# Two graph attention layers over 3125 nodes and 53125 edges

A Trainium2 kernel in raw Bass, and a series of changes to it. Each change is traced through the code, then its result is given.

Raw per-engine streams run two attention layers over 416 edge tiles and 25 node blocks, arranged as 440 tile-block visits in 28 groups of 16, with the last group holding only two quarters of four visits. `run_groups` issues groups 0 to 3, then a hardware loop over groups 4 to 24, then the tail, and buffers such as `G` and `S` rotate over three slots. GPSIMD gathers table rows by indirect DMA, ScalarE builds one-hot matrices and exponentials, VectorE does scores, running maxima and the sums in `acc`, and TensorE does the transposes and matmuls through eight PSUM banks. Between the layers the node features are normalised and projected to queries, keys and values. Order between engines rests on explicit semaphores; the loop semaphores are shared by both layers, with layer 1 counting from a base equal to layer 0's total.

## The inputs

The reference program's inputs, by name, type and shape:

~~~text
x: float32 [3125, 128]
src: int32 [53125]
dst: int32 [53125]
edge_attr_32: float32 [53125, 32]
L0_gnn_W: float32 [128, 128]
L0_gnn_att: float32 [256]
L0_gnn_bias: float32 [128]
L1_gnn_Wq: float32 [128, 128]
L1_gnn_bq: float32 [128]
L1_gnn_Wk: float32 [128, 128]
L1_gnn_bk: float32 [128]
L1_gnn_Wv: float32 [128, 128]
L1_gnn_bv: float32 [128]
L1_gnn_We: float32 [32, 8]
L1_gnn_be: float32 [8]
L1_gnn_Wo: float32 [128, 128]
L1_gnn_bo: float32 [128]
L1_gnn_gamma: float32 [128]
L1_gnn_beta: float32 [128]
~~~

## The kernel

This version passes the check below. Parts that the changes do not touch are left out, as marked.

~~~python
from contextlib import ExitStack
import concourse.bass as bass
from concourse import mybir
F32 = mybir.dt.float32
BF16 = mybir.dt.bfloat16
I32 = mybir.dt.int32
ALU = mybir.AluOpType
ACT = mybir.ActivationFunctionType
AX = mybir.AxisListType
NODES, EDGES, F, ED, H = 3125, 53125, 128, 32, 8
DH = F // H
P = 128
BN = 125
BLOCKS = NODES // BN
TILES = -(-EDGES // P)
FULL = EDGES // P
REST = EDGES - FULL * P
GV = P // H
GROUPS = -(-(TILES + BLOCKS - 1) // GV)
VISITS = GROUPS * GV
USED = TILES + BLOCKS - 1
LASTQ = -(-(USED - (GROUPS - 1) * GV) // (P // 32))
QUARTERS = 4 * (GROUPS - 1) + LASTQ
SUMMED = QUARTERS * 4
UNROLL = 3
QV = 4
VP = 112
VK = VISITS // VP
GK = VP // GV
SLOT = DH + 2
W0 = F + H
W1 = 2 * F
ROW = 2 * P + 2
ATTR_C = 16
AG = -(-TILES // ATTR_C)
PAD_DST = 4000
BIG = float(2 ** 100)
LOW = -BIG
SLOPE = 0.2
CHUNKS = [(s, min(3, BLOCKS - s)) for s in range(0, BLOCKS, 3)]
PAIRS = -(-BLOCKS // 2)
FOURS = -(-BLOCKS // 4)
NORM_CHUNKS = 3
FAR = 10000.0
X_PARTS = [(0, 1), (1, 3), (3, 6), (6, len(CHUNKS))]
class Signal:
    def __init__(self, s, base):
        self.s, self.base = s, base
def gnn_kernel(nc, x, src, dst, edge_attr, w0, att, bias0, wq, bq, wk, bk, wv, bv, we, be, wo, bo, gamma,
               beta, out):
    ctx = ExitStack()
    def sb(name, shape, dt=F32):
        return ctx.enter_context(nc.sbuf_tensor(name, shape, dt))
    def sem(name):
        return ctx.enter_context(nc.semaphore(name))
    def wait(eng, s, value):
        if not isinstance(value, int) or value > 0:
            if isinstance(s, Signal):
                eng.wait_ge(s.s, s.base + value)
            else:
                eng.wait_ge(s, value)
    with ctx:
        edge_rows = nc.dram_tensor("edge_rows", (TILES + 1, ROW), I32, kind="Internal").ap()
        bias_rows = nc.dram_tensor("bias_rows", (TILES + 1, P * H), F32, kind="Internal").ap()
        attr_tail = nc.dram_tensor("attr_tail", (AG * ATTR_C, ED), F32, kind="Internal").ap()
        table0 = nc.dram_tensor("table0", (NODES, W0), F32, kind="Internal").ap()
        table1 = nc.dram_tensor("table1", (NODES, W1), F32, kind="Internal").ap()
# ... lines 68 to 78 left out
        G = sb("G", [P, UNROLL, GV, W1])
# ... lines 80 to 89 left out
        S = sb("S", [P, UNROLL, GV, BN])
        ST_ = sb("ST", [P, GV, P])
        ST = ST_[0:BN, :, :]
        ST_b = ST_[0:BN, :, :].rearrange("p v e -> p (v e)").bitcast(BF16)[:, 0:GV * P].rearrange("p (v e) -> p v e", v=GV)
        PV = sb("PV", [P, GV, H, SLOT])
# ... lines 95 to 119 left out
            (P, (2, 3 * BN), F32), (VP, (GK, GV * H), F32)))
        nst_, rows_f = views(PV[:, :, :, :].rearrange("p v h k -> p (v h k)"), 0, (
            (BN, (6, BLOCKS * H), F32), (VP, (VK, ROW), F32)))
        nst = nst_.rearrange("p k (b h) -> p k b h", h=H)
        pen = sb("pen", [P, GROUPS, P + 1], BF16)
        pcur = sb("pcur", [P, UNROLL, P + 1], BF16)
        idx_all = sb("idx_all", [P, VISITS], I32)
        lid = sb("lid", [P, VISITS])
        first_lid = sb("first_lid", [H, GROUPS])
        raw = sb("raw", [P, GV, H])
        sc = sb("sc", [P, GV, H])
        es = sb("es", [P, 2, GV, H])
        esT = sb("esT", [P, P])
        smax = sb("smax", [P, P])
        FR = sb("FR", [P, 2, P])
        RH = sb("RH", [P, 2, GV])
        D = sb("D", [H, UNROLL, 2, GV + 1])
        CCM = sb("CCM", [P, 2, GV])
        CC = sb("CC", [P, 2])
        FF = sb("FF", [P, P])
        MM = sb("MM", [P, P])
        DD = sb("DD", [P, 2, P])
        EP = sb("EP", [P, 2, P])
        PS = sb("PS", [P, P])
        DF = sb("DF", [H, 2])
        R8 = sb("R8", [H, H])
        OHF = sb("OHF", [H, BN])
        AL = sb("AL", [BN, H])
# ... lines 148 to 161 left out
        FL = sb("FL", [TILES // QV, 2, QV])
# ... lines 163 to 168 left out
        WA = sb("WA", [P, F + 2 * H])
# ... lines 170 to 178 left out
        bank = [ctx.enter_context(nc.psum_tensor(f"bank{i}", [P, 512], F32)) for i in range(8)]
# ... lines 180 to 189 left out
        s_rows = sem("rows_in")
        s_const = sem("constants")
        s_pool = sem("pool_done")
        s_v = sem("vector_done")
        s_fl, s_cuts = sem("tiles_below"), sem("tiles_below_summed")
        s_tidx, s_rowsf, s_vlid = sem("tile_index"), sem("rows_as_float"), sem("visit_ids")
        s_vt, s_vte = sem("visit_transposes"), sem("visit_copies")
        s_pent, s_pene = sem("pen_spread"), sem("pen_copied")
        s_penfree = sem("pen_bank_free")
        s_idx0 = sem("first_indices")
        s_watt, s_wps, s_wc = sem("att_blocks"), sem("weights_products"), sem("weights_ready")
        s_tab = [sem("table0_out"), sem("table1_out")]
        s_ebout, s_ebin, s_ebt, s_ebe = sem("bias_rows_out"), sem("bias_rows_in"), sem("bias_transposed"), sem("bias_copied")
        s_ebfin = sem("bias_complete")
        s_out = sem("out_written")
        s_kvb, s_qmm, s_q, s_gain, s_res = (sem(n) for n in (
            "keys_values_complete", "queries_projected", "queries_complete", "gain_applied", "result"))
        NODE_SEMS = ("halves", "xc", "std", "inverse", "scales", "hn", "hT_ps", "hT", "feat", "feat_out", "feat_done")
        LOOP_SEMS = dict(S_ready=QUARTERS, distances=QUARTERS, t_done=QUARTERS, st_ready=QUARTERS, expanded=QUARTERS, qk_done=0,
                         score_parts=GROUPS, scores_ready=GROUPS, es_ready=GROUPS, scoreT=GROUPS, esT_ready=GROUPS,
                         smax_ready=GROUPS, edge_scans=2 * GROUPS, rh_ready=GROUPS, hop1=GROUPS, x_done=GROUPS,
                         carry=GROUPS, u_done=GROUPS, hop2=GROUPS, cc_mul=GROUPS, cc_done=GROUPS, f_done=GROUPS,
                         m_done=GROUPS, dd_ready=2 * GROUPS, p_ready=GROUPS, ps_ready=GROUPS, pT=GROUPS, pcols=GROUPS,
                         pv_ready=QUARTERS, mm_done=SUMMED, acc_added=SUMMED, df=2 * GROUPS, r8_ready=GROUPS,
                         ohf_ready=GROUPS, al_mm=GROUPS, al_ready=GROUPS, rescaled=GROUPS,
                         pcur_ready=GROUPS)
        loop_sem = {k: sem(k) for k in LOOP_SEMS}
        class Layer:
            def __init__(self, n):
                self.sem = {k: sem(f"{k}_{n}") for k in NODE_SEMS} | loop_sem
                self.base = {k: (n == 1) * v for k, v in LOOP_SEMS.items()}
            def __getitem__(self, k):
                return Signal(self.sem[k], self.base.get(k, 0))
        L = [Layer(0), Layer(1)]
# ... lines 224 to 226 left out
        NODE_SEMS = NODE_SEMS[:6]
        F_ = Layer("f")
        block = ctx.enter_context(nc.Block())
        def quarters(g):
            return 0 if g < 0 or g >= GROUPS else LASTQ if g == GROUPS - 1 else 4
        def gathered(n, u, j, i):
            rounds = sum(j < quarters(g) for g in range(u, GROUPS, UNROLL))
            return 16 * QV * (i + 1 + n * rounds)
        def node_bank(k):
            return (ex + ms)[k % 4]
        def run_groups(eng, step, behind=2):
            for g in range(UNROLL + 1):
                step(g, g % UNROLL, g // UNROLL, quarters(g), g > 0, quarters(g - 2))
            rounds = (GROUPS - 1) // UNROLL - 1
            with eng.Fori(1, rounds) as i:
                for k in range(UNROLL):
                    step(UNROLL * i + (1 + k), (1 + k) % UNROLL, i + (1 + k) // UNROLL, 4, True, 4)
            for g in range(UNROLL * rounds + 1, GROUPS + behind):
                step(g, g % UNROLL, g // UNROLL, quarters(g), g <= GROUPS, quarters(g - 2))
        def has_attr(g, new):
            return new > 0 and not (isinstance(g, int) and g >= AG)
        def attr_done(q):
            return min(q + 1, AG) if isinstance(q, int) else q + 1
        @block.sync
        def _(sp):
            x_v = x.rearrange("(b p) f -> p b f", p=BN)
            def load_x(k):
                b0, b1 = CHUNKS[X_PARTS[k][0]][0], sum(CHUNKS[X_PARTS[k][1] - 1])
                sp.dma_start(xs[:, b0:b1, :], x_v[:, b0:b1, :]).then_inc(s_x[k], 16)
            a = 96 * QV * P
# ... lines 257 to 265 left out
            sp.dma_start(Wo[:, :], wo).then_inc(s_w, 16)
            sp.wait_ge(s_v, 1)
            for c in range(QV):
                sp.dma_start(WeBD[ED * c:ED * c + ED, c, :], we).then_inc(s_w, 16)
            for k, b in enumerate((bias0, bq, bk, bv, bo, gamma, beta)):
                sp.dma_start(rowv[:, k, :], b.rearrange("(a f) -> a f", a=1).to_broadcast([BN, F])).then_inc(s_w, 16)
            sp.dma_start(be_r[:, :], be.rearrange("(a f) -> a f", a=1).to_broadcast([P, H])).then_inc(s_w, 16)
            m = EDGES - 127 * TILES
            sp.dma_start(attr_tail[0:m, :], edge_attr[127 * TILES:EDGES, :]).then_inc(s_tail, 16)
            sp.dma_start(attr_tail[m:AG * ATTR_C, :], ones[0:AG * ATTR_C - m, 0:ED]).then_inc(s_tail, 16)
            sp.wait_ge(s_acc0, 1)
            sp.dma_start(bias_rows[TILES:TILES + 1, :], acc[0:1, :, :].rearrange("p b f -> p (b f)")[:, 0:P * H]).then_inc(s_bz, 16)
            table0_v = table0.rearrange("(b p) f -> p b f", p=BN)
            for n, (b0, nb) in enumerate(CHUNKS):
                wait(sp, L[0]["feat_out"], n + 1)
                sp.dma_start(table0_v[:, b0:b0 + nb, :], h0[:, b0:b0 + nb, :]).then_inc(s_tab[0], 16)
            sp.wait_ge(s_tail, 32)
            sp.wait_ge(s_penfree, -(-GROUPS // 3))
            def step(g, u, i, new, mid, old):
                if not has_attr(g, new):
                    return
                wait(sp, a_T, g - UNROLL + 1)
                to = attr_in[:, u, :]
                for lo, hi in ((0, 112), (112, 127)):
                    sp.dma_start(to[lo:hi, :],
                                 bass.AP(tensor=edge_attr.tensor, offset=lo * TILES * ED + g * (ATTR_C * ED),
                                         ap=[[TILES * ED, hi - lo], [1, ATTR_C * ED]])).then_inc(s_attr[u], 16)
                sp.dma_start(to[127:128, :], bass.AP(tensor=attr_tail.tensor, offset=g * (ATTR_C * ED),
                                                     ap=[[ATTR_C * ED, 1], [1, ATTR_C * ED]])).then_inc(s_attr[u], 16)
            run_groups(sp, step, behind=0)
            sp.wait_ge(a_out, AG)
# ... lines 297 to 299 left out
            for n, (b0, nb) in enumerate(CHUNKS):
                wait(sp, s_kvb, -(-(b0 + nb) // 2))
                sp.dma_start(table1_v[:, b0:b0 + nb, :], kv[:, b0:b0 + nb, :]).then_inc(s_tab[1], 16)
            out_v = out.rearrange("(b p) f -> p b f", p=BN)
            for n, (b0, nb) in enumerate(CHUNKS):
                sp.wait_ge(s_res, n + 1)
                sp.dma_start(out_v[:, b0:b0 + nb, :], work[:, b0:b0 + nb, :]).then_inc(s_out, 16)
            sp.wait_ge(s_out, 16 * len(CHUNKS))
            sp.wait_ge(s_tab[0], 16 * len(CHUNKS))
            sp.wait_ge(s_tab[1], 16 * len(CHUNKS))
            sp.wait_ge(s_ebout, 16)
            sp.wait_ge(s_er, 160)
            sp.wait_ge(s_bz, 16)
        @block.gpsimd
        def _(pool):
            n = [0]
            Rep4 = Rep.rearrange("p r (v h) -> p r v h", h=H)
            def then(ins):
                n[0] += 1
                ins.then_inc(s_pool, 1)
                pool.wait_ge(s_pool, n[0])
# ... lines 321 to 353 left out
            for k in range(VK):
                pool.indirect_dma_start(rows_i[:, k, :], None, edge_rows,
                                        bass.IndirectOffsetOnAxis(ap=tidx[:, k:k + 1], axis=0)).then_inc(s_rows, 16)
            pool.memset(acc[:, :, :], 0.0).then_inc(s_acc0, 1)
            def gathers(n, table, w):
                s = L[n]
                for g in range(GROUPS):
                    u = g % UNROLL
                    for j in range(quarters(g)):
                        if n == 1 and g == UNROLL - 1 and j == 0:
                            pool.wait_ge(s_ebt, VK * H)
                        wait(pool, s["pv_ready"], 4 * (g - UNROLL) + j + 1)
                        for v in range(QV * j, QV * j + QV):
                            pool.indirect_dma_start(
                                G[:, u, v, 0:w], None, table,
                                bass.IndirectOffsetOnAxis(ap=idx_all[:, g * GV + v:g * GV + v + 1], axis=0)
                            ).then_inc(s_gath[u][j], 16)
            pool.wait_ge(s_idx0, 1)
            pool.wait_ge(s_tab[0], 16 * len(CHUNKS))
            gathers(0, table0, W0)
            pool.wait_ge(s_ebout, 16)
            pool.wait_ge(s_bz, 16)
            wait(pool, L[0]["pv_ready"], 4 * (GROUPS - 1))
            for k in range(VK):
                pool.indirect_dma_start(bias_v[:, k, :, :].rearrange("p e h -> p (e h)"), None, bias_rows,
                                        bass.IndirectOffsetOnAxis(ap=tidx[:, k:k + 1], axis=0)).then_inc(s_ebin, 16)
            pool.wait_ge(s_tab[1], 16 * len(CHUNKS))
            gathers(1, table1, W1)
        @block.scalar
        def _(act):
            act.dma_start(w0n[:, :], w0).then_inc(s_w0, 16)
            for k in range(2):
                act.dma_start(attc[:, k:k + 1], att.rearrange("(t p a) -> t p a", p=P, a=1)[k]).then_inc(s_w0, 16)
            act.dma_start(edge_rows[0:FULL, 0:P], src[0:FULL * P].rearrange("(t c) -> t c", c=P)).then_inc(s_er, 16)
            act.dma_start(edge_rows[1:FULL, P:ROW],
                          bass.AP(tensor=dst.tensor, offset=P - 1, ap=[[P, FULL - 1], [1, P + 2]])).then_inc(s_er, 16)
            act.wait_ge(s_const, 1)
            act.dma_start(edge_rows[0:1, P + 1:ROW], dst[0:P + 1].rearrange("(a c) -> a c", a=1)).then_inc(s_er, 16)
# ... lines 392 to 401 left out
            act.wait_ge(s_wps, 2)
            act.activation(WA[:, 0:F], sm[:, 0:F], ACT.Copy).then_inc(s_wc, 1)
            act.activation(WA[:, F:F + 2 * H], sm[:, F:F + 2 * H], ACT.Copy).then_inc(s_wc, 1)
            def spread(s, c):
                wait(act, s["xc"], c + 1)
                b0, nb = CHUNKS[c]
                act.activation(st[:, 4, b0:b0 + nb], mv[:, b0:b0 + nb, 1], ACT.Sqrt, bias=eps[:, 0:1]).then_inc(s.sem["std"], 1)
            def normalised(s, c, to, source, func):
                wait(act, s["scales"], c + 1)
                b0, nb = CHUNKS[c]
                for b in range(b0, b0 + nb):
                    last = act.activation(to[:, b, :], source[:, b, :], func, bias=st[:, 1, b:b + 1], scale=st[:, 5, b:b + 1])
                last.then_inc(s.sem["hn"], 1)
            def features0(n):
                b0, nb = CHUNKS[n]
                wait(act, L[0]["feat"], n + 1)
                got = ex[n % 2][0:BN, 0:nb * (F + 2 * H)].rearrange("p (b f) -> p b f", b=nb)
                act.activation(h0[:, b0:b0 + nb, :], got[:, :, 0:W0], ACT.Copy).then_inc(L[0].sem["feat_out"], 1)
                act.activation(nd[:, b0:b0 + nb, 0:H], got[:, :, W0:W0 + H], ACT.Copy).then_inc(L[0].sem["feat_done"], 1)
            for k in range(len(CHUNKS) + 3):
                if k < len(CHUNKS):
                    spread(L[0], k)
                if 0 <= k - 1 < len(CHUNKS):
                    normalised(L[0], k - 1, hn, xs, ACT.Relu)
                if 0 <= k - 3:
                    features0(k - 3)
            act.wait_ge(s_vt, 2)
            act.activation(idx_all[:, 0:VISITS], tp[0][:, 0:VISITS], ACT.Copy).then_inc(s_vte, 1)
            act.activation(lid[:, :], tp[1][:, 0:VISITS], ACT.Copy).then_inc(s_vte, 1)
            act.wait_ge(s_vte, 2)
            act.sem_inc(s_idx0, 1)
            act.wait_ge(s_vt, 3)
            for k, w in enumerate((H * SLOT, F, 3 * 2 * H)):
                act.activation(offs[k], ex[0][0:1, 0:VISITS], ACT.Copy, scale=float(w)).then_inc(s_vte, 1)
            act.wait_ge(s_vt, 4)
            for k in range(2):
                to = chain_pen[:, k, :].rearrange("p (g v) -> p g v", v=GV)
                act.activation(to[:, :, ::-1] if k else to, bank[4 + k][0:H, 0:VISITS].rearrange("p (g v) -> p g v", v=GV),
                               ACT.Copy, scale=BIG).then_inc(s_vte, 1)
            act.wait_ge(s_vt, 5)
            act.activation(first_lid[:, :], sm[0:H, 256:256 + GROUPS], ACT.Copy).then_inc(s_vte, 1)
            for c in range(-(-GROUPS // 3)):
                ng = min(3, GROUPS - 3 * c)
                act.wait_ge(s_pent, c + 1)
                wait(act, s_penfree, c - 1)
                act.activation(prod[:, c % 2, 0:ng * (P + 2)], ms[c % 2][:, 0:ng * (P + 2)], ACT.Copy,
                               scale=BIG).then_inc(s_pene, 1)
            def layer(n):
                s = L[n]
                pen_f = pen[:, :, :].rearrange("p g e -> p (g e)")
                def evac(g, j):
                    wait(act, s["t_done"], 4 * g + j + 1)
                    wait(act, s["expanded"], 4 * (g - 1) + j + 1)
                    act.activation((ST if n else ST_b)[:, QV * j:QV * j + QV, :],
                                   tp[j % 2][0:BN, :].rearrange("p (v e) -> p v e", v=QV), ACT.Copy).then_inc(s.sem["st_ready"], 1)
                def one_hot(g, u, j):
                    wait(act, s["mm_done"], GV * (g - UNROLL + 1))
                    for v in range(QV * j, QV * j + QV):
                        last = act.activation(S[:, u, v, :], iota_n[:, 0:BN], ACT.Abs,
                                              bias=lid[:, bass.ds(g * GV + v, 1)], scale=-1.0)
                    last.then_inc(s.sem["distances"], 1)
                    wait(act, s["distances"], 4 * g + j + 1)
                    act.activation(S[:, u, QV * j:QV * j + QV, :], S[:, u, QV * j:QV * j + QV, :], ACT.Relu,
                                   bias=ones[:, 0:1], scale=-1.0).then_inc(s.sem["S_ready"], 1)
                def step(g, u, i, new, mid, old):
                    q = g - 1
                    k = 2 - n
                    if new:
                        one_hot(g, u, 0)
                    if mid and n == 0:
                        wait(act, s["scoreT"], q + 1)
                        wait(act, s["dd_ready"], 2 * q)
                        act.activation(esT[:, :], sT[:, P:2 * P], ACT.Copy).then_inc(s.sem["esT_ready"], 1)
                    if new:
                        for j in range(new):
                            if j + 1 < new:
                                one_hot(g, u, j + 1)
                            evac(g, j)
                    if mid:
                        wait(act, s["dd_ready"], k * (q + 1))
                        wait(act, s["pT"], q)
                        act.activation(EP[:, 0:k, :], DD[:, 0:k, :], ACT.Exp).then_inc(s.sem["p_ready"], 1)
                    if new:
                        if n == 0:
                            wait(act, s["expanded"], 4 * g + new)
                            wait(act, s["scoreT"], g)
                            wait(act, s["score_parts"], g)
                            act.activation(es[:, :, :, :], ex[0][:, 0:GV * 2 * H].rearrange("p (v k h) -> p k v h", k=2, h=H), ACT.Copy).then_inc(s.sem["es_ready"], 1)
                        if n == 0 and has_attr(g, new):
                            wait(act, a_T, g + 1)
                            wait(act, a_mm, g)
                            act.activation(attrT[:, :], ex[1][:, :], ACT.Copy).then_inc(a_Te, 1)
                    if mid:
                        wait(act, s["al_mm"], q + 1)
                        wait(act, s["rescaled"], q)
                        act.activation(AL[:, :], sm[0:BN, 128:128 + H], ACT.Exp).then_inc(s.sem["al_ready"], 1)
                    if new:
                        wait(act, s["m_done"], g - UNROLL + 1)
                        if n == 0:
                            wait(act, s["ps_ready"], g - UNROLL + 1)
                        act.activation(pcur[:, u, :], pen_f[:, bass.ds(g * (P + 1), P + 1)], ACT.Copy).then_inc(s.sem["pcur_ready"], 1)
                    if mid:
                        wait(act, s["pT"], q + 1)
                        wait(act, s["mm_done"], GV * q)
                        act.activation(PV[:, :, :, DH:DH + k].rearrange("p v h k -> p (v h) k"),
                                       sT[:, 2 * P:(2 + k) * P].rearrange("p (k c) -> p c k", k=k), ACT.Copy).then_inc(s.sem["pcols"], 1)
                    if n == 0 and has_attr(g, new):
                        wait(act, a_mm, g + 1)
                        act.activation(eb_nat[:, bass.ds(g * (ATTR_C * H), ATTR_C * H)], sm[:, 256:256 + ATTR_C * H],
                                       ACT.Copy).then_inc(a_out, 1)
                run_groups(act, step)
            act.wait_ge(s_penfree, -(-GROUPS // 3))
            layer(0)
            for k in range(len(CHUNKS) + 1):
                if k < len(CHUNKS):
                    spread(L[1], k)
                if k:
                    normalised(L[1], k - 1, hn, xs, ACT.Relu)
                    b0, nb = CHUNKS[k - 1]
                    wait(act, L[1]["hT_ps"], k)
                    act.activation(HT_all[:, b0 * BN:(b0 + nb) * BN], tp[(k - 1) % 2][:, 0:nb * BN], ACT.Copy).then_inc(L[1].sem["hT"], 1)
            for h in range(H):
                act.wait_ge(s_ebt, VK * (h + 1))
                act.activation(ebias[:, :, h], tp[h % 2][:, 0:VISITS], ACT.Identity, bias=be_r[:, h:h + 1]).then_inc(s_ebe, 1)
            act.wait_ge(s_qmm, FOURS)
            layer(1)
            def msgs_transposed(n):
                act.wait_ge(s_fT, n + 1)
                wait(act, s_fo, n - 1)
                nb = CHUNKS[n][1]
                act.activation(HT[:, n % 2, 0:nb * BN], tp[n % 2][:, 0:nb * BN], ACT.Copy).then_inc(s_fTe, 1)
            for k in range(len(CHUNKS) + 3):
                if k < len(CHUNKS):
# ... lines 535 to 540 left out
        def _(pe):
# ... lines 542 to 549 left out
            def transposes(s, n, b0, nb):
                wait(pe, s["hn"], n + 1)
                wait(pe, s["hT"], n - 1)
                for k in range(nb):
                    last = pe.transpose(tp[n % 2][:, k * BN:k * BN + BN], hn[:, b0 + k, :], ident[0:BN, 0:BN])
                last.then_inc(s.sem["hT_ps"], 1)
# ... lines 556 to 738 left out
            for i in range(FOURS):
                wait(pe, s_kvb, max(p + 1 for p in range(PAIRS) if p % 4 == i % 4))
                wait(pe, s_q, i - 3)
                for b in range(4 * i, min(4 * i + 4, BLOCKS)):
                    last = pe.matmul(node_bank(i)[0:BN, (b % 4) * F:(b % 4 + 1) * F], HT_all[:, b * BN:b * BN + BN],
                                     Wqkv[:, 0:F], start=True, stop=True)
                last.then_inc(s_qmm, 1)
            wait(pe, L[1]["hT"], len(CHUNKS))
            pe.wait_ge(s_ebin, 16 * VK)
            for h in range(H):
                wait(pe, s_ebe, h - 1)
                for k in range(VK):
                    pe.transpose(tp[h % 2][:, VP * k:VP * k + VP], bias_v[:, k, :, h], ident[0:VP, 0:VP]).then_inc(s_ebt, 1)
            pe.wait_ge(s_ebe, H)
            pe.wait_ge(s_q, FOURS)
            layer(1)
            def projected(n):
                b0, nb = CHUNKS[n]
                pe.wait_ge(s_fTe, n + 1)
                wait(pe, s_fh, n - 1)
                for k in range(nb):
                    last = pe.matmul(ex[n % 2][0:BN, k * F:k * F + F], HT[:, n % 2, k * BN:k * BN + BN], Wo[:, :],
                                     start=True, stop=True)
                last.then_inc(s_fo, 1)
# ... lines 763 to 772 left out
        def _(ve):
            n_v = [0]
            def then(ins):
                n_v[0] += 1
                ins.then_inc(s_v, 1)
                ve.wait_ge(s_v, n_v[0])
            regs = [ve.alloc_register(f"ve_off{k}") for k in range(GV)]
            ve.memset(WeBD[:, :, :], 0.0).then_inc(s_v, 1)
            ve.memset(D[:, :, :, :], LOW).then_inc(s_v, 1)
            n_v[0] += 2
            ve.memset(eps[:, :], 1e-5).then_inc(s_eps, 1)
            nb_ = BLOCKS - 1
            t4 = TILES // QV
            ve.wait_ge(s_const, 2)
            ve.tensor_copy(thr_row[:, :], thr_i[:, :]).then_inc(s_v, 1)
            n_v[0] += 1
            then(ve.tensor_copy(vcol[:, :], vcol_i[:, :]))
# ... lines 790 to 794 left out
            ve.tensor_reduce(below.rearrange("p w b -> p (w b)"), before_, AX.X, ALU.add).then_inc(s_fl, 1)
            ve.tensor_scalar(vstat[:, 0, :], vcol[:, :], FAR, None, op0=ALU.subtract).then_inc(s_v, 1)
            ve.memset(cuts[:, 6, :], 0.0).then_inc(s_v, 1)
            ve.tensor_copy(iota_n[:, :], iota_i[:, :]).then_inc(s_v, 1)
            n_v[0] += 3
            ve.wait_ge(s_v, n_v[0])
            first_in, last_in, inside, rank, visit, tile = (cuts[:, k, :] for k in range(6))
            ve.wait_ge(s_cuts, 1)
# ... lines 803 to 807 left out
            def visits_by_cut(to, limit, cut, op):
                then(ve.tensor_tensor(cmpb[:, VK * to:VK * to + VK, :], cut.unsqueeze(1).to_broadcast([VP, VK, nb_]),
                                      limit.unsqueeze(2).to_broadcast([VP, VK, nb_]), op))
# ... lines 811 to 816 left out
            for k in range(2):
                ve.tensor_scalar(attblk[:, k * H:k * H + H], headmask[:, :], attc[:, k:k + 1], None, op0=ALU.mult).then_inc(s_v, 1)
            n_v[0] += 2
            ve.wait_ge(s_v, n_v[0])
            ve.sem_inc(s_watt, 1)
            def halves_of(s, c, source):
                b0, nb = CHUNKS[c]
                for b in range(b0, b0 + nb):
                    last = ve.bn_stats(halves[:, b, :], source[:, b, :])
                last.then_inc(s.sem["halves"], 1)
            def moments(s, c):
                wait(ve, s["halves"], c + 1)
                b0, nb = CHUNKS[c]
                for b in range(b0, b0 + nb):
                    last = ve.bn_aggr(mv[:, b, :], halves[:, b, :])
                last.then_inc(s.sem["xc"], 1)
            def inverses(s, c):
                wait(ve, s["std"], c + 1)
                b0, nb = CHUNKS[c]
                ve.reciprocal(st[:, 5, b0:b0 + nb], st[:, 4, b0:b0 + nb]).then_inc(s.sem["inverse"], 1)
            def shifts(s, c):
                wait(ve, s["inverse"], c + 1)
                b0, nb = CHUNKS[c]
                ve.scalar_tensor_tensor(st[:, 1, b0:b0 + nb], mv[:, b0:b0 + nb, 0], -1.0, st[:, 5, b0:b0 + nb],
                                        op0=ALU.mult, op1=ALU.mult).then_inc(s.sem["scales"], 1)
            def transposed0(n):
                wait(ve, L[0]["hT_ps"], n + 1)
                wait(ve, L[0]["feat"], n - 1)
                nb = CHUNKS[n][1]
                ve.tensor_copy(HT[:, n % 2, 0:nb * BN], tp[n % 2][:, 0:nb * BN]).then_inc(L[0].sem["hT"], 1)
# ... lines 847 to 892 left out
            n_v[0] += 1
            ve.wait_ge(s_v, n_v[0])
            then(ve.tensor_copy(nd3[:, :, 0, :], nd[:, :, :]))
            then(ve.tensor_tensor(nd[:, :, :], nd[:, :, :], nd3[:, :, 0, :], ALU.subtract))
# ... lines 897 to 899 left out
            ve.wait_ge(s_w, 16 * 16)
            ve.tensor_reduce(Hsel[:, :], ident[:, :].rearrange("p (v h) -> p h v", h=H), AX.X, ALU.add).then_inc(s_v, 1)
            ve.tensor_scalar(Wqkv[:, 0:F], Wqkv[:, 0:F], DH ** -0.5, None, op0=ALU.mult).then_inc(s_v, 1)
            n_v[0] += 2
            then(ve.tensor_scalar(rowv[:, 1, :], rowv[:, 1, :], DH ** -0.5, None, op0=ALU.mult))
# ... lines 905 to 912 left out
            def layer(n):
# ... lines 914 to 916 left out
                def step(g, u, i, new, mid, old):
# ... lines 918 to 923 left out
                    off = []
                    def load_offsets(k):
                        if old:
                            half = regs[k * GV // 2:(k + 1) * GV // 2]
                            ve.load(half, offs[0][:, bass.ds(r * GV + k * (GV // 2), GV // 2)])
                            off.extend(ve.snap(x, min_val=0, max_val=(BLOCKS - 1) * H * SLOT) for x in half)
                    def qk_product(j):
                        if j >= new or n == 0:
                            return
                        ve.wait_ge(s_gath[u][j], gathered(n, u, j, i))
                        wait(ve, s["expanded"], 4 * g + j + 1)
                        wait(ve, s["score_parts"], 4 * g + j - 1)
                        ve.tensor_tensor(prod[:, j % 2, :].rearrange("p (v f) -> p v f", v=QV),
                                         ex[j % 2][:, :].rearrange("p (v f) -> p v f", v=QV),
                                         G[:, u, QV * j:QV * j + QV, 0:F], ALU.mult).then_inc(s.sem["qk_done"], 1)
                    def qk_sum(j):
                        if j >= new or n == 0:
                            return
                        wait(ve, s["qk_done"], 4 * g + j + 1)
                        wait(ve, s["scores_ready"], g)
                        ve.tensor_reduce(raw[:, QV * j:QV * j + QV, :].rearrange("p v h -> p (v h)"),
                                         prod[:, j % 2, :].rearrange("p (c d) -> p c d", d=DH), AX.X,
                                         ALU.add).then_inc(s.sem["score_parts"], 1)
                    def score_sum():
                        if not new or n == 1:
                            return
                        for j in range(new):
                            ve.wait_ge(s_gath[u][j], gathered(n, u, j, i))
                        wait(ve, s["es_ready"], g + 1)
                        wait(ve, s["scores_ready"], g)
# ... lines 954 to 974 left out
                    def edge_scans():
                        if not mid:
                            return
                        wait(ve, s["pcur_ready"], q + 1)
                        if n == 0:
                            wait(ve, s["smax_ready"], q + 1)
                        else:
                            wait(ve, s["scoreT"], q + 1)
                        wait(ve, s["rh_ready"], q)
                        ve.tensor_tensor_scan(FR[:, 0, :], p0, score, LOW, ALU.add, ALU.max).then_inc(s.sem["edge_scans"], 1)
                        ve.tensor_tensor_scan(FR[:, 1, :], p1[:, ::-1], score[:, ::-1], LOW, ALU.add, ALU.max).then_inc(s.sem["edge_scans"], 1)
                    def edge_maxima():
                        if not mid:
                            return
                        wait(ve, s["edge_scans"], 2 * q + 2)
                        wait(ve, s["hop1"], q)
                        ve.tensor_tensor(RH[:, :, :], Vsel[:, :].unsqueeze(1).to_broadcast([P, 2, GV]),
                                         FR[:, :, P - 1:P].to_broadcast([P, 2, GV]), ALU.mult).then_inc(s.sem["rh_ready"], 1)
                    def visit_scans():
                        if not mid:
                            return
                        wait(ve, s["hop1"], q + 1)
                        wait(ve, s["carry"], q)
                        wait(ve, s["hop2"], q)
                        ve.tensor_tensor_scan(d[:, 0, 1:GV + 1], chain_pen[:, 0, bass.ds(q * GV, GV)], sm[0:H, 0:GV],
                                              d[:, 0, 0:1], ALU.add, ALU.max).then_inc(s.sem["x_done"], 1)
                        ve.tensor_tensor_scan(d[:, 1, GV - 1::-1], chain_pen[:, 1, bass.ds(q * GV, GV)],
                                              sm[0:H, GV:2 * GV][:, ::-1], LOW, ALU.add, ALU.max).then_inc(s.sem["u_done"], 1)
                    def carry():
                        if not mid:
                            return
                        wait(ve, s["x_done"], q + 1)
                        ve.tensor_copy(e[:, 0, 0:1], d[:, 0, GV:GV + 1]).then_inc(s.sem["carry"], 1)
                    def outer_maxima():
                        if not mid:
                            return
                        wait(ve, s["hop2"], q + 1)
                        wait(ve, s["cc_done"], q)
                        ve.tensor_tensor(CCM[:, :, :], sm[:, 64:64 + 2 * GV].rearrange("p (k v) -> p k v", k=2),
                                         Vsel[:, :].unsqueeze(1).to_broadcast([P, 2, GV]), ALU.mult).then_inc(s.sem["cc_mul"], 1)
# ... lines 1015 to 1021 left out
                    def forward_maxima():
                        if not mid:
                            return
                        wait(ve, s["cc_done"], q + 1)
                        wait(ve, s["m_done"], q)
                        ve.tensor_tensor_scan(FF[:, :], p0, score, CC[:, 0:1], ALU.add, ALU.max).then_inc(s.sem["f_done"], 1)
                    def node_maxima():
                        if not mid:
                            return
                        wait(ve, s["f_done"], q + 1)
                        wait(ve, s["dd_ready"], (2 - n) * q)
                        wait(ve, s["df"], 2 * q)
                        ve.tensor_tensor_scan(MM[:, ::-1], p1[:, ::-1], FF[:, ::-1], CC[:, 1:2], ALU.add, ALU.max).then_inc(s.sem["m_done"], 1)
                    def differences():
                        if not mid:
                            return
                        wait(ve, s["m_done"], q + 1)
                        wait(ve, s["p_ready"], q)
                        if n == 0:
                            ve.tensor_tensor(DD[:, 1, :], esT[:, :], MM[:, :], ALU.subtract).then_inc(s.sem["dd_ready"], 1)
                        ve.tensor_tensor(DD[:, 0, :], sT[:, 0:P], MM[:, :], ALU.subtract).then_inc(s.sem["dd_ready"], 1)
                        wait(ve, s["al_mm"], q)
                        wait(ve, s["r8_ready"], q)
                        ve.tensor_tensor(DF[:, 0:1], CC[0:H, 0:1], MM[0:H, 0:1], ALU.subtract).then_inc(s.sem["df"], 1)
                        ve.tensor_scalar(OHF[:, :], iota_n[0:H, 0:BN], first_lid[:, bass.ds(q, 1)], None, op0=ALU.is_equal).then_inc(s.sem["ohf_ready"], 1)
                    def shrink():
                        if not mid:
                            return
                        wait(ve, s["df"], 2 * q + 1)
                        ve.tensor_scalar(DF[:, 1:2], DF[:, 0:1], 0.0, -200.0, op0=ALU.min, op1=ALU.max).then_inc(s.sem["df"], 1)
# ... lines 1052 to 1063 left out
                    def weigh(j):
                        if j >= old:
                            return
                        wait(ve, s["pcols"], r + 1)
                        wait(ve, s["mm_done"], GV * r)
                        c0 = F if n else 0
                        rows = G[:, ur, QV * j:QV * j + QV, c0:c0 + F].rearrange("p v (h d) -> p v h d", h=H)
                        ve.tensor_tensor(PV[:, QV * j:QV * j + QV, :, 0:DH], rows,
                                         PV[:, QV * j:QV * j + QV, :, DH:DH + 1].to_broadcast([P, QV, H, DH]), ALU.mult).then_inc(s.sem["pv_ready"], 1)
                    def rescale():
                        if not old:
                            return
                        wait(ve, s["al_ready"], r + 1)
                        wait(ve, s["acc_added"], GV * r)
                        a = acc_f[:, bass.ds(off[0], H * SLOT)].rearrange("p (h k) -> p h k", h=H)
                        ve.tensor_tensor(a, a, AL[:, :].unsqueeze(2).to_broadcast([BN, H, SLOT]), ALU.mult).then_inc(s.sem["rescaled"], 1)
                    def add(v):
                        if v >= old * QV:
                            return
                        if v == 0:
                            wait(ve, s["rescaled"], r + 1)
                        if v % 2 == 0:
                            wait(ve, s["mm_done"], GV * r + v + 2)
                        wait(ve, s["acc_added"], GV * r + v)
                        a = acc_f[:, bass.ds(off[v], H * SLOT)]
                        o = ms[v % 4 // 2][0:BN, (v % 2) * 256:(v % 2) * 256 + H * SLOT]
                        ve.tensor_tensor(a, a, o, ALU.add).then_inc(s.sem["acc_added"], 1)
                    load_offsets(0)
                    weigh(0)
                    load_offsets(1)
                    loop_max()
                    weigh(1)
                    edge_scans()
                    rescale()
                    edge_maxima()
                    add(0)
                    visit_scans()
                    add(1)
                    carry()
                    add(2)
                    weigh(2)
                    outer_maxima()
                    add(3)
                    outer_columns()
                    add(4)
                    forward_maxima()
                    add(5)
                    node_maxima()
                    add(6)
                    differences()
                    weigh(3)
                    add(7)
                    shrink()
                    qk_product(0)
                    add(8)
# ... lines 1119 to 1143 left out
            def flat(t):
                return t.rearrange("p b (h d) -> p b h d", d=DH)
            accm = accs[:, :, :, 0:DH]
            def part_of(k):
                last = CHUNKS[min(k + NORM_CHUNKS, len(CHUNKS)) - 1]
                return slice(CHUNKS[k][0], last[0] + last[1])
# ... lines 1150 to 1165 left out
            def keys_values(p):
                nb = min(2, BLOCKS - 2 * p)
                wait(ve, L[1]["feat"], 2 * p + nb)
                ve.tensor_tensor(kv[:, 2 * p:2 * p + nb, :], node_bank(p)[0:BN, 0:nb * 2 * F].rearrange("p (b f) -> p b f", b=nb),
                                 rowv[:, 2:4, :].rearrange("p k f -> p (k f)").unsqueeze(1).to_broadcast([BN, nb, 2 * F]),
                                 ALU.add).then_inc(s_kvb, 1)
# ... lines 1172 to 1238 left out
_INS = ['x', 'src', 'dst', 'edge_attr_32', 'L0_gnn_W', 'L0_gnn_att', 'L0_gnn_bias', 'L1_gnn_Wq', 'L1_gnn_bq',
        'L1_gnn_Wk', 'L1_gnn_bk', 'L1_gnn_Wv', 'L1_gnn_bv', 'L1_gnn_We', 'L1_gnn_be', 'L1_gnn_Wo', 'L1_gnn_bo',
        'L1_gnn_gamma', 'L1_gnn_beta']
_OUTS = [((3125, 128), 'float32')]
def kernel(**inputs):
# ... lines 1244 to 1249 left out
    for name in _INS:
        a = _np.ascontiguousarray(inputs[name])
        arrays[f"in_{name}_dram"] = a
        args.append(nc.dram_tensor(f"in_{name}_dram", a.shape, _mybir.dt.from_np(a.dtype), kind="ExternalInput").ap())
    for i, (shape, dtype) in enumerate(_OUTS):
        dt = _mybir.dt.from_np(_np.dtype(dtype))
        args.append(nc.dram_tensor(f"out_{i}_dram", shape, dt, kind="ExternalOutput").ap())
# ... lines 1257 to 1261 left out
~~~

## The check

Each version is built for the chip and then run in the instruction-level simulator with its race detector on. The run must end, and the outputs must be finite and agree with the reference within bounds. A version can fail by a data race (a PSUM bank conflict among them), a semaphore race, a deadlock, NaN or inf, wrong values, a read of memory that it has not written, or a refusal by the build. The simulator fills memory that was never written with NaN and refuses most reads of bytes that still belong to an earlier tile.

## Change 1, to the kernel above

This one passes the check and is taken as given; a later change starts from it.

~~~diff
--- before.py
+++ after.py
@@ -193,6 +193,7 @@
         s_v = sem("vector_done")
         s_fl, s_cuts = sem("tiles_below"), sem("tiles_below_summed")
         s_tidx, s_rowsf, s_vlid = sem("tile_index"), sem("rows_as_float"), sem("visit_ids")
+        s_vneg = sem("minus_visit_ids")
         s_vt, s_vte = sem("visit_transposes"), sem("visit_copies")
         s_pent, s_pene = sem("pen_spread"), sem("pen_copied")
         s_penfree = sem("pen_bank_free")
@@ -204,6 +205,7 @@
         s_out = sem("out_written")
         s_kvb, s_qmm, s_q, s_gain, s_res = (sem(n) for n in (
             "keys_values_complete", "queries_projected", "queries_complete", "gain_applied", "result"))
+        s_go = sem("quarters_gathered")
         NODE_SEMS = ("halves", "xc", "std", "inverse", "scales", "hn", "hT_ps", "hT", "feat", "feat_out", "feat_done")
         LOOP_SEMS = dict(S_ready=QUARTERS, distances=QUARTERS, t_done=QUARTERS, st_ready=QUARTERS, expanded=QUARTERS, qk_done=0,
                          score_parts=GROUPS, scores_ready=GROUPS, es_ready=GROUPS, scoreT=GROUPS, esT_ready=GROUPS,
~~~

## Change 2, on top of change 1

~~~diff
--- before.py
+++ after.py
@@ -123,8 +123,10 @@
         nst = nst_.rearrange("p k (b h) -> p k b h", h=H)
         pen = sb("pen", [P, GROUPS, P + 1], BF16)
         pcur = sb("pcur", [P, UNROLL, P + 1], BF16)
-        idx_all = sb("idx_all", [P, VISITS], I32)
+        idx_all = sb("idx_all", [P, VISITS + UNROLL * GV], I32)
+        idx_stage = sb("idx_stage", [P, UNROLL, GV], I32)
         lid = sb("lid", [P, VISITS])
+        minus_lid = sb("minus_lid", [P, VISITS])
         first_lid = sb("first_lid", [H, GROUPS])
         raw = sb("raw", [P, GV, H])
         sc = sb("sc", [P, GV, H])
@@ -214,7 +216,7 @@
                          m_done=GROUPS, dd_ready=2 * GROUPS, p_ready=GROUPS, ps_ready=GROUPS, pT=GROUPS, pcols=GROUPS,
                          pv_ready=QUARTERS, mm_done=SUMMED, acc_added=SUMMED, df=2 * GROUPS, r8_ready=GROUPS,
                          ohf_ready=GROUPS, al_mm=GROUPS, al_ready=GROUPS, rescaled=GROUPS,
-                         pcur_ready=GROUPS)
+                         idx_staged=GROUPS - UNROLL, pcur_ready=GROUPS)
         loop_sem = {k: sem(k) for k in LOOP_SEMS}
         class Layer:
             def __init__(self, n):
@@ -249,6 +251,8 @@
             return new > 0 and not (isinstance(g, int) and g >= AG)
         def attr_done(q):
             return min(q + 1, AG) if isinstance(q, int) else q + 1
+        def restages(g):
+            return not (isinstance(g, int) and g + UNROLL >= GROUPS)
         @block.sync
         def _(sp):
             x_v = x.rearrange("(b p) f -> p b f", p=BN)
@@ -359,17 +363,19 @@
             pool.memset(acc[:, :, :], 0.0).then_inc(s_acc0, 1)
             def gathers(n, table, w):
                 s = L[n]
-                for g in range(GROUPS):
-                    u = g % UNROLL
-                    for j in range(quarters(g)):
-                        if n == 1 and g == UNROLL - 1 and j == 0:
-                            pool.wait_ge(s_ebt, VK * H)
+                def step(g, u, i, new, mid, old):
+                    if n == 1 and isinstance(g, int) and g == UNROLL - 1:
+                        pool.wait_ge(s_ebt, VK * H)
+                    wait(pool, s["idx_staged"], g - (UNROLL - 1))
+                    for j in range(new):
                         wait(pool, s["pv_ready"], 4 * (g - UNROLL) + j + 1)
+                        pool.sem_inc(s_go, 1)
                         for v in range(QV * j, QV * j + QV):
                             pool.indirect_dma_start(
                                 G[:, u, v, 0:w], None, table,
-                                bass.IndirectOffsetOnAxis(ap=idx_all[:, g * GV + v:g * GV + v + 1], axis=0)
+                                bass.IndirectOffsetOnAxis(ap=idx_stage[:, u, v:v + 1], axis=0)
                             ).then_inc(s_gath[u][j], 16)
+                run_groups(pool, step, behind=0)
             pool.wait_ge(s_idx0, 1)
             pool.wait_ge(s_tab[0], 16 * len(CHUNKS))
             gathers(0, table0, W0)
@@ -379,6 +385,7 @@
             for k in range(VK):
                 pool.indirect_dma_start(bias_v[:, k, :, :].rearrange("p e h -> p (e h)"), None, bias_rows,
                                         bass.IndirectOffsetOnAxis(ap=tidx[:, k:k + 1], axis=0)).then_inc(s_ebin, 16)
+            pool.wait_ge(s_idx0, 2)
             pool.wait_ge(s_tab[1], 16 * len(CHUNKS))
             gathers(1, table1, W1)
         @block.scalar
@@ -430,8 +437,9 @@
             act.wait_ge(s_vt, 2)
             act.activation(idx_all[:, 0:VISITS], tp[0][:, 0:VISITS], ACT.Copy).then_inc(s_vte, 1)
             act.activation(lid[:, :], tp[1][:, 0:VISITS], ACT.Copy).then_inc(s_vte, 1)
+            act.activation(minus_lid[:, :], tp[1][:, 0:VISITS], ACT.Copy, scale=-1.0).then_inc(s_vneg, 1)
             act.wait_ge(s_vte, 2)
-            act.sem_inc(s_idx0, 1)
+            act.activation(idx_stage[:, :, :].rearrange("p u v -> p (u v)"), idx_all[:, 0:UNROLL * GV], ACT.Copy).then_inc(s_idx0, 1)
             act.wait_ge(s_vt, 3)
             for k, w in enumerate((H * SLOT, F, 3 * 2 * H)):
                 act.activation(offs[k], ex[0][0:1, 0:VISITS], ACT.Copy, scale=float(w)).then_inc(s_vte, 1)
@@ -460,7 +468,7 @@
                     wait(act, s["mm_done"], GV * (g - UNROLL + 1))
                     for v in range(QV * j, QV * j + QV):
                         last = act.activation(S[:, u, v, :], iota_n[:, 0:BN], ACT.Abs,
-                                              bias=lid[:, bass.ds(g * GV + v, 1)], scale=-1.0)
+                                              bias=minus_lid[:, bass.ds(g * GV + v, 1)])
                     last.then_inc(s.sem["distances"], 1)
                     wait(act, s["distances"], 4 * g + j + 1)
                     act.activation(S[:, u, QV * j:QV * j + QV, :], S[:, u, QV * j:QV * j + QV, :], ACT.Relu,
@@ -502,6 +510,10 @@
                         if n == 0:
                             wait(act, s["ps_ready"], g - UNROLL + 1)
                         act.activation(pcur[:, u, :], pen_f[:, bass.ds(g * (P + 1), P + 1)], ACT.Copy).then_inc(s.sem["pcur_ready"], 1)
+                    if new and restages(g):
+                        for j in range(new):
+                            act.wait_ge(s_gath[u][j], gathered(n, u, j, i))
+                        act.activation(idx_stage[:, u, :], idx_all[:, bass.ds((g + UNROLL) * GV, GV)], ACT.Copy).then_inc(s.sem["idx_staged"], 1)
                     if mid:
                         wait(act, s["pT"], q + 1)
                         wait(act, s["mm_done"], GV * q)
@@ -514,6 +526,10 @@
                 run_groups(act, step)
             act.wait_ge(s_penfree, -(-GROUPS // 3))
             layer(0)
+            for g in range(GROUPS - UNROLL, GROUPS):
+                for j in range(quarters(g)):
+                    act.wait_ge(s_gath[g % UNROLL][j], gathered(0, g % UNROLL, j, g // UNROLL))
+            act.activation(idx_stage[:, :, :].rearrange("p u v -> p (u v)"), idx_all[:, 0:UNROLL * GV], ACT.Copy).then_inc(s_idx0, 1)
             for k in range(len(CHUNKS) + 1):
                 if k < len(CHUNKS):
                     spread(L[1], k)
@@ -780,8 +796,9 @@
                 ve.wait_ge(s_v, n_v[0])
             regs = [ve.alloc_register(f"ve_off{k}") for k in range(GV)]
             ve.memset(WeBD[:, :, :], 0.0).then_inc(s_v, 1)
+            ve.memset(idx_all[:, VISITS:], 0).then_inc(s_v, 1)
             ve.memset(D[:, :, :, :], LOW).then_inc(s_v, 1)
-            n_v[0] += 2
+            n_v[0] += 3
             ve.memset(eps[:, :], 1e-5).then_inc(s_eps, 1)
             nb_ = BLOCKS - 1
             t4 = TILES // QV
~~~

The gathers become a hardware loop reading indices from `idx_stage`, which the scalar engine refills from `idx_all`, and `one_hot` takes its bias from a new `minus_lid`. Two things are to be checked: whether each refill of `idx_stage[:, u, :]` lands after the gathers reading the old indices and before those needing the new, and whether `minus_lid` is complete before `one_hot` reads it.

A bulk copy fills all three slots from `idx_all[:, 0:UNROLL * GV]`, and its completion raises `s_idx0`, which Pool awaits. Scalar step `g` then waits for each quarter's `s_gath[u][j]` to reach `gathered(n, u, j, i)`, 64 per trip. Group g + 3 cannot add to that count before it is staged, so all of group g's gathers have landed. The refill raises `idx_staged` to g + 1, and Pool's wait for `g - (UNROLL - 1)` names exactly the refill of step g - 3. Steps 0 to 24 refill: 25 increments, the base `GROUPS - UNROLL`. Between layers ACT waits for groups 25 to 27, reloads the slots and raises `s_idx0` to 2, which Pool awaits.

`minus_lid` is written and read by ACT alone, and nothing waits on `s_vneg`. ScalarE's queue is strict FIFO. Seventeen activations stand between write and first read: one `idx_stage`, three `offs`, two `chain_pen`, one `first_lid`, ten pen chunks. The Trainium skill's "VectorE: DVE Perf Modes" page measures the stale operand between two consecutive instructions and says that one Vector op in between removes it. ACT also waits for `s_penfree` to reach 10 before `layer(0)`. The guard `wait(act, s_penfree, c - 1)` shows that count as the release of the `prod` buffers that the ten pen chunks fill, so it cannot reach 10 before activations queued behind the `minus_lid` write have finished. `one_hot` therefore sees finished values.

Verdict: it passes the check.

Result: the version passed the check.

## Change 3, on top of change 2

~~~diff
--- before.py
+++ after.py
@@ -465,6 +465,8 @@
                     act.activation((ST if n else ST_b)[:, QV * j:QV * j + QV, :],
                                    tp[j % 2][0:BN, :].rearrange("p (v e) -> p v e", v=QV), ACT.Copy).then_inc(s.sem["st_ready"], 1)
                 def one_hot(g, u, j):
+                    if isinstance(g, int) and g == 0 and j == 0:
+                        act.wait_ge(s_vneg, 1)
                     wait(act, s["mm_done"], GV * (g - UNROLL + 1))
                     for v in range(QV * j, QV * j + QV):
                         last = act.activation(S[:, u, v, :], iota_n[:, 0:BN], ACT.Abs,
@@ -541,7 +543,6 @@
             for h in range(H):
                 act.wait_ge(s_ebt, VK * (h + 1))
                 act.activation(ebias[:, :, h], tp[h % 2][:, 0:VISITS], ACT.Identity, bias=be_r[:, h:h + 1]).then_inc(s_ebe, 1)
-            act.wait_ge(s_qmm, FOURS)
             layer(1)
             def msgs_transposed(n):
                 act.wait_ge(s_fT, n + 1)
~~~

This change makes the scalar engine wait on `s_vneg` before its first `one_hot` of each layer, and removes its `s_qmm` wait before `layer(1)`. Two things are to be checked: whether the query matmuls have finished reading `HT_all` before the scalar engine's `layer(1)` writes any memory they use, and whether the `s_vneg` wait is reached after the increment that satisfies it has been issued.

The query loop on the tensor engine issues seven batches that read `HT_all`. After it, in the same stream, come the bias transposes: eight heads of `VK` = 4, each with `.then_inc(s_ebt, 1)`, 32 in all. The scalar engine's `ebias` loop waits `act.wait_ge(s_ebt, VK * (h + 1))`, so its last trip needs all 32, and that loop stands before `layer(1)`. The Trainium skill's "TensorE: Matmul & The Clock Gate" page states that matmuls start and complete in program order, and that a transpose is a matmul. A count of 32 therefore means every query matmul has completed, and with it every read of `HT_all`. The scalar engine's `layer(1)` starts behind that, without `s_qmm`.

`s_vneg` is raised once, by the `minus_lid` activation in the scalar prologue, ahead of both `layer` calls on the same queue. The new wait asks for 1, and an integer `g == 0` with `j == 0` occurs once per layer. The nearest wait ahead of that activation is `act.wait_ge(s_vt, 2)`, and no printed wait consumes the count, so both waits are met by an instruction already issued.

Verdict: it passes the check.

Result: the version passed the check.

## Change 4, on top of change 2

~~~diff
--- before.py
+++ after.py
@@ -465,6 +465,8 @@
                     act.activation((ST if n else ST_b)[:, QV * j:QV * j + QV, :],
                                    tp[j % 2][0:BN, :].rearrange("p (v e) -> p v e", v=QV), ACT.Copy).then_inc(s.sem["st_ready"], 1)
                 def one_hot(g, u, j):
+                    if isinstance(g, int) and g == 0 and j == 0:
+                        act.wait_ge(s_vneg, 1)
                     wait(act, s["mm_done"], GV * (g - UNROLL + 1))
                     for v in range(QV * j, QV * j + QV):
                         last = act.activation(S[:, u, v, :], iota_n[:, 0:BN], ACT.Abs,
@@ -768,7 +770,6 @@
                 for k in range(VK):
                     pe.transpose(tp[h % 2][:, VP * k:VP * k + VP], bias_v[:, k, :, h], ident[0:VP, 0:VP]).then_inc(s_ebt, 1)
             pe.wait_ge(s_ebe, H)
-            pe.wait_ge(s_q, FOURS)
             layer(1)
             def projected(n):
                 b0, nb = CHUNKS[n]
~~~

This change makes the scalar engine wait on `s_vneg` before its first `one_hot` of each layer, and removes the tensor engine's `s_q` wait before `layer(1)`. Two things are to be checked: whether the vector engine has read the projected queries out of the `node_bank` banks before `layer(1)` overwrites them, and whether the completed queries are in SBUF before `layer(1)`'s matmuls read them.

The query loop writes `node_bank(i)`, which is `(ex + ms)[i % 4]`, for i = 0 to 6. Its guard `wait(pe, s_q, i - 3)` reaches 3 at i = 6, covering the vector engine's reads of i = 0, 1 and 2. The fifth read, i = 4, is of `ex[0]`. Before `layer(1)` the tensor engine then waits on `hT` and `s_ebe` from ScalarE and `s_ebin` from the gathers. None of them waits for a query read by the vector engine.

In `layer(1)` the first expansion lands in `ex[0]`, the buffer `qk_product(0)` reads. Its one-hot operand comes through `S_ready`, `t_done` and `st_ready`, raised by ScalarE and TensorE. So that write can meet the fifth query read on the same bank and quadrants, which the Trainium skill's "PSUM — Partial Sum Buffer" page calls a collision that the hardware does not arbitrate.

The completed queries do not have the same gap: a count of 3 covers blocks 0 to 11, and from its third quarter on the layer 1 expansion waits for `qk_done`, which VectorE raises after all its query adds. A fault there would need a visit to block 12 or higher among visits 0 to 7, while the bank clash needs only the first write into `ex[0]`, so the bank comes first.

Verdict: it fails with a data race.

Result: the version failed with a data race.

~~~text
PsumBankConflict: PSUM bank conflict (core 0): PE WRITE(bank2) and the earlier DVE READ(bank2) both use PSUM bank 2, partitions 0-31, and nothing orders them: the earlier instruction is DVE instruction #1408 and engine PE is only synchronized with DVE instructions through #1406. Two engines may not access one 2048-byte PSUM bank within the same 32-partition quadrant at the same time, reads included and whether or not their bytes overlap (here partitions 0-124 on DVE and 0-127 on PE): the bank is one single-ported RAM per partition and the hardware does not arbitrate. On trn2 the NEFF runs to completion and NRT reports TRAINIUM_NC_ERROR_TYPE_PSUM_COLLISION (NRT_EXEC_COMPLETED_WITH_ERR, code 1004), a colliding read can return corrupted data and a colliding Activation or DVE write is mostly dropped; measured for every pairing of a PE write, an Activation read or write and a DVE read or write in one block, clean across quadrants and across banks. Order the two with a semaphore wait, or put them on different banks. (neuron-cc's scheduler fences such pairs, in a pass concourse does not run; Tile serializes the accesses to each PSUM bank.)
[cut]
~~~
